# Attention phase, tensor-engine instruction order: transposes, projection, weight work and probability-value matmuls re-placed within each key tile

A Trainium2 kernel in raw Bass, reviewed for correctness before it was run.

## The reference

~~~python
import numpy as np
import jax
import jax.numpy as jnp
def _softmax(x, axis=-1):
    return jax.nn.softmax(x, axis=axis)
def _gelu(x):
    return jax.nn.gelu(x, approximate=True)
def _silu(x):
    return jax.nn.silu(x)
def _sigmoid(x):
    return jax.nn.sigmoid(x)
def _layernorm(x, axis=-1, eps=1e-05):
    m = jnp.mean(x, axis=axis, keepdims=True)
    v = jnp.var(x, axis=axis, keepdims=True)
    return (x - m) / jnp.sqrt(v + eps)
def _scatter_add(tgt, idx, src, axis=0):
    return tgt.at[idx].add(src)
def _segment_sum(src, seg, n):
    return jax.ops.segment_sum(src, seg, n)
kernel_name = 'mk_flamingo_gated_d1_seqx_r4_95a286'
def setup_inputs(seed: int=0):
    np.random.seed(seed)
    _w = jnp.asarray
    def _rec_inputs():
        import jax
        import jax.numpy as jnp
        _rk = jax.random.key(seed)
        x = 7.22e-05 + 1 * jax.random.normal(jax.random.fold_in(_rk, 1), (8, 512, 256), jnp.float32)
        _lenS = 512 - jax.random.randint(jax.random.fold_in(_rk, 7), (8,), 0, max(1, 512 // 4) + 1, jnp.int32)
        _lenS2 = 512 - jax.random.randint(jax.random.fold_in(_rk, 8), (8,), 0, max(1, 512 // 4) + 1, jnp.int32)
        _ctx_1024P = jax.random.normal(jax.random.fold_in(_rk, 11), (8, 16, 256), jnp.float32)
        _ctx_1024c = jax.random.dirichlet(jax.random.fold_in(_rk, 511), 0.3 * jnp.ones((16,), jnp.float32), (8, 512))
        _ctx_1024t = jnp.einsum('bsk,bkd->bsd', _ctx_1024c, _ctx_1024P)
        _ctx_1024t = _ctx_1024t * jax.lax.rsqrt(jnp.mean(jnp.square(_ctx_1024t)) + 1e-12) * 0.953939
        ctx_1024 = 4.13588e-05 + 0.999923 * (_ctx_1024t + 0.3 * jax.random.normal(jax.random.fold_in(_rk, 611), (8, 512, 256), jnp.float32))
        _g = jax.random.normal(jax.random.fold_in(_rk, 9001), (2, 1), jnp.float32)
        _g = jnp.sign(_g) * jnp.maximum(jnp.abs(_g), 1.0) + (_g == 0) * 1.0
        g_xattn = _g[0]
        g_ffn = _g[1]
        return (x, ctx_1024, g_xattn, g_ffn)
    x, ctx_1024, g_xattn, g_ffn = _rec_inputs()
    def _L0_xattn_setup():
        import jax, jax.numpy as jnp
        import numpy as np
        D_MODEL = 256
        NUM_HEADS = 16
        HEAD_DIM = D_MODEL // NUM_HEADS
        MAX_SEQ = 128
        def rope_tables(seq_len, dim):
            inv_freq = 1.0 / 10000.0 ** (jnp.arange(0, dim, 2, dtype=jnp.float32) / dim)
            t = jnp.arange(seq_len, dtype=jnp.float32)
            freqs = jnp.einsum('i,j->ij', t, inv_freq)
            emb = jnp.concatenate([freqs, freqs], axis=-1)
            return (jnp.cos(emb), jnp.sin(emb))
        def rotate_half(x):
            x1, x2 = jnp.split(x, 2, axis=-1)
            return jnp.concatenate([-x2, x1], axis=-1)
        key = jax.random.key(seed)
        ks = jax.random.split(key, 12)
        B, S, D = (16, 128, D_MODEL)
        s = 1.0 / np.sqrt(D)
        inp = {'query': jax.random.normal(ks[0], (B, S, D), jnp.float32), 'key': jax.random.normal(ks[1], (B, S, D), jnp.float32), 'value': jax.random.normal(ks[2], (B, S, D), jnp.float32), 'Wq': jax.random.normal(ks[3], (D, D), jnp.float32) * s, 'bq': jnp.zeros((D,), jnp.float32), 'Wk': jax.random.normal(ks[4], (D, D), jnp.float32) * s, 'bk': jnp.zeros((D,), jnp.float32), 'Wv': jax.random.normal(ks[5], (D, D), jnp.float32) * s, 'bv': jnp.zeros((D,), jnp.float32), 'Wo': jax.random.normal(ks[6], (D, D), jnp.float32) * s, 'bo': jnp.zeros((D,), jnp.float32)}
        return inp
    _L0_xattn_all = _L0_xattn_setup()
    _L0_xattn_in = {k: v for k, v in _L0_xattn_all.items() if k in ('Wq', 'bq', 'Wk', 'bk', 'Wv', 'bv', 'Wo', 'bo')}
    del _L0_xattn_all
    def _L0_ffn_setup():
        import jax, jax.numpy as jnp
        import numpy as np
        QMAX = 127.0
        def _ste_round(v):
            return v + jax.lax.stop_gradient(jnp.round(v) - v)
        def _act_fake_quant(x, clip_factor):
            scale = jax.nn.sigmoid(clip_factor) * jnp.max(jnp.abs(x)) / QMAX
            return jnp.clip(_ste_round(x / scale), -QMAX - 1.0, QMAX) * scale
        def _weight_fake_quant(w):
            scale = jnp.max(jnp.abs(w), axis=1, keepdims=True) / QMAX
            return jnp.clip(_ste_round(w / scale), -QMAX - 1.0, QMAX) * scale
        key = jax.random.key(seed)
        k1, k2, k3, k4 = jax.random.split(key, 4)
        B, S, H, I = (8, 2048, 256, 704)
        return {'x': jax.random.normal(k1, (B, S, H), dtype=jnp.float32), 'clip_x': jnp.full((1,), 4.0, dtype=jnp.float32), 'clip_down': jnp.full((1,), 4.0, dtype=jnp.float32), 'w_gate': jax.random.normal(k2, (I, H), dtype=jnp.float32) * 0.02, 'w_up': jax.random.normal(k3, (I, H), dtype=jnp.float32) * 0.02, 'w_down': jax.random.normal(k4, (H, I), dtype=jnp.float32) * 0.02}
    _L0_ffn_all = _L0_ffn_setup()
    _L0_ffn_in = {k: v for k, v in _L0_ffn_all.items() if k in ('clip_x', 'clip_down', 'w_gate', 'w_up', 'w_down')}
    del _L0_ffn_all
    return {'x': x, 'ctx_1024': ctx_1024, 'g_xattn': g_xattn, 'g_ffn': g_ffn, 'L0_xattn_Wq': _L0_xattn_in['Wq'], 'L0_xattn_bq': _L0_xattn_in['bq'], 'L0_xattn_Wk': _L0_xattn_in['Wk'], 'L0_xattn_bk': _L0_xattn_in['bk'], 'L0_xattn_Wv': _L0_xattn_in['Wv'], 'L0_xattn_bv': _L0_xattn_in['bv'], 'L0_xattn_Wo': _L0_xattn_in['Wo'], 'L0_xattn_bo': _L0_xattn_in['bo'], 'L0_ffn_clip_x': _L0_ffn_in['clip_x'], 'L0_ffn_clip_down': _L0_ffn_in['clip_down'], 'L0_ffn_w_gate': _L0_ffn_in['w_gate'], 'L0_ffn_w_up': _L0_ffn_in['w_up'], 'L0_ffn_w_down': _L0_ffn_in['w_down']}
def reference(x, ctx_1024, g_xattn, g_ffn, L0_xattn_Wq, L0_xattn_bq, L0_xattn_Wk, L0_xattn_bk, L0_xattn_Wv, L0_xattn_bv, L0_xattn_Wo, L0_xattn_bo, L0_ffn_clip_x, L0_ffn_clip_down, L0_ffn_w_gate, L0_ffn_w_up, L0_ffn_w_down):
    import jax
    import jax.numpy as jnp
    def _L0_xattn_ref(query, key, value, Wq, bq, Wk, bk, Wv, bv, Wo, bo):
        import jax, jax.numpy as jnp
        import numpy as np
        D_MODEL = 256
        NUM_HEADS = 16
        HEAD_DIM = D_MODEL // NUM_HEADS
        MAX_SEQ = 128
        def rope_tables(seq_len, dim):
            inv_freq = 1.0 / 10000.0 ** (jnp.arange(0, dim, 2, dtype=jnp.float32) / dim)
            t = jnp.arange(seq_len, dtype=jnp.float32)
            freqs = jnp.einsum('i,j->ij', t, inv_freq)
            emb = jnp.concatenate([freqs, freqs], axis=-1)
            return (jnp.cos(emb), jnp.sin(emb))
        def rotate_half(x):
            x1, x2 = jnp.split(x, 2, axis=-1)
            return jnp.concatenate([-x2, x1], axis=-1)
        B, S, D = query.shape
        H, Hd = (NUM_HEADS, HEAD_DIM)
        scale = Hd ** (-0.5)
        def proj(x, W, b):
            y = jnp.einsum('bsd,ed->bse', x, W) + b
            return y.reshape(B, S, H, Hd).transpose(0, 2, 1, 3)
        q = proj(query, Wq, bq)
        k = proj(key, Wk, bk)
        v = proj(value, Wv, bv)
        cos, sin = rope_tables(S, Hd)
        cos = cos[None, None]
        sin = sin[None, None]
        q = q * cos + rotate_half(q) * sin
        k = k * cos + rotate_half(k) * sin
        attn = jnp.einsum('bhqd,bhkd->bhqk', q, k) * scale
        attn_w = jax.nn.softmax(attn, axis=-1)
        out = jnp.einsum('bhqk,bhkd->bhqd', attn_w, v)
        out = out.transpose(0, 2, 1, 3).reshape(B, S, D)
        out = jnp.einsum('bsd,ed->bse', out, Wo) + bo
        return out
    def _L0_ffn_ref(x, clip_x, clip_down, w_gate, w_up, w_down):
        import jax, jax.numpy as jnp
        import numpy as np
        QMAX = 127.0
        def _ste_round(v):
            return v + jax.lax.stop_gradient(jnp.round(v) - v)
        def _act_fake_quant(x, clip_factor):
            scale = jax.nn.sigmoid(clip_factor) * jnp.max(jnp.abs(x)) / QMAX
            return jnp.clip(_ste_round(x / scale), -QMAX - 1.0, QMAX) * scale
        def _weight_fake_quant(w):
            scale = jnp.max(jnp.abs(w), axis=1, keepdims=True) / QMAX
            return jnp.clip(_ste_round(w / scale), -QMAX - 1.0, QMAX) * scale
        xq = _act_fake_quant(x, clip_x[0])
        gate = jnp.einsum('bsh,ih->bsi', xq, _weight_fake_quant(w_gate))
        up = jnp.einsum('bsh,ih->bsi', xq, _weight_fake_quant(w_up))
        h = _act_fake_quant(jax.nn.silu(gate) * up, clip_down[0])
        return jnp.einsum('bsi,hi->bsh', h, _weight_fake_quant(w_down))
    x = x + jnp.tanh(g_xattn[0]) * _L0_xattn_ref(_layernorm(x, axis=-1), ctx_1024, ctx_1024, L0_xattn_Wq, L0_xattn_bq, L0_xattn_Wk, L0_xattn_bk, L0_xattn_Wv, L0_xattn_bv, L0_xattn_Wo, L0_xattn_bo)
    x = x + jnp.tanh(g_ffn[0]) * _L0_ffn_ref(_layernorm(x, axis=-1), L0_ffn_clip_x, L0_ffn_clip_down, L0_ffn_w_gate, L0_ffn_w_up, L0_ffn_w_down)
    return x
_drawn_inputs = setup_inputs
def setup_inputs(seed=0):
    import zlib
    import numpy as np
    out = dict(_drawn_inputs(seed))
    spreads = {'L0_xattn_bq': (0.0, 0.673),
     'L0_xattn_bk': (0.0, 0.8),
     'L0_xattn_bv': (0.0, 0.1),
     'L0_xattn_bo': (0.0, 0.1)}
    factors = {}
    for name, (base, spread) in spreads.items():
        noise = np.random.default_rng([zlib.crc32(name.encode()), seed]).standard_normal(out[name].shape)
        drawn = base * np.exp(spread * noise) if base else spread * noise
        out[name] = jnp.asarray(drawn.astype(out[name].dtype))
    for name, factor in factors.items():
        out[name] = (out[name] * factor).astype(out[name].dtype)
    return out
~~~

## The kernel before

This version passed the check below.

Parts that the change does not touch are left out, as marked.

~~~python
from contextlib import ExitStack
import numpy as np
import concourse.bass as bass
from concourse import mybir
F32 = mybir.dt.float32
BF16 = mybir.dt.bfloat16
ALU = mybir.AluOpType
ACT = mybir.ActivationFunctionType
AX = mybir.AxisListType
B, S, D = 8, 512, 256
H, HD = 16, 16
INNER = 704
P = 128
NT = B * S // P
TPB = S // P
KC = D // P
HPU = 4
UPB = H // HPU
NU = B * UPB
TERMS_Q = (0, 0, 0, 1, 1, 2)
TERMS_K = (0, 1, 2, 0, 1, 0)
NTERM = len(TERMS_Q)
ROWS = NTERM * HD
MROWS = 2
EPS = 1e-5
QMAX = 127.0
MAGIC = 12582912.0
SCALE = HD ** -0.5
NI = INNER // P
REST = INNER - NI * P
NIC = NI + 1
NROW = 2 * NIC + KC * NIC * P // D
PAIRS = NT // 8
SLOTS = 2 * NI + 1
DMA = 16
# ... lines 36 to 41 left out
def wait_if(eng, sem, value):
    if not isinstance(value, int) or value > 0:
        eng.wait_ge(sem, value)
def is_first(b):
    return isinstance(b, int) and b == 0
def beyond_second(b):
    return not isinstance(b, int) or b >= 2
def is_last(b):
    return isinstance(b, int) and b == B - 1
def build(nc, a, scratch, out_dram):
    top = ExitStack()
    with top:
        def sb(stack, name, shape, dt=F32):
            return stack.enter_context(nc.sbuf_tensor(name, shape, dt))
        def ps(stack, name, shape, dt=F32):
            return stack.enter_context(nc.psum_tensor(name, shape, dt))
        def sem(name):
            return top.enter_context(nc.semaphore(name))
        X = sb(top, "X", [P, NT, D])
        V = sb(top, "V", [P, NT, D])
# ... lines 62 to 79 left out
        WD = NROW - KC
# ... lines 81 to 85 left out
        LN_CONST = (0.5, 0.25, 1.0 / D, EPS, -0.5)
# ... lines 87 to 92 left out
        LN_STEPS = 9
# ... lines 94 to 127 left out
        NLOAD = 2 * NTERM * DMA
# ... lines 129 to 187 left out
        NSTORE = 3 * DMA
        def behind(T, n):
            return not isinstance(T, int) or T >= n
        def pe_tile(pe, T, b, i, tail):
            r = i % 2
            if not tail:
# ... lines 194 to 200 left out
                if i % 2 == 0:
                    pe.wait_ge(ctx_in[hf], DMA * (b + 1))
                if is_first(T):
                    pe.wait_ge(kv_in, DMA)
                if behind(T, 2):
# ... lines 206 to 209 left out
                if behind(T, 2):
                    pe.wait_ge(rot_ready, T - 1)
                if is_first(T):
                    pe.wait_ge(b_ready, 3)
                nc.tensor.matmul(qk_ps[r][:], onesb[:], b_parts[:], start=True, stop=False, skip_group_check=True)
# ... lines 215 to 217 left out
                pe.wait_ge(xnT_ready, T + 1)
                if is_first(T):
                    pe.wait_ge(q_in, 2 * DMA)
                for c in range(KC):
# ... lines 222 to 257 left out
        def dve_tile(dve, T, i, tail):
            r = i % 2
            if not (tail or is_first(T)):
                x_normalise(dve, T, r)
            if behind(T, 1) and tail < 2:
# ... lines 263 to 300 left out
        CONSTS = 6
        with nc.Block() as block:
            @block.sync
            def _(sp):
# ... lines 305 to 309 left out
                def body(b, unit=None):
                    for hf in range(2):
                        if not is_first(b):
                            sp.wait_ge(qk_ready, TPB * (b - 1) + 2 * hf + 2)
                            sp.dma_start(ctx[hf][:], ctx_v[:, :, bass.ds(b * S + hf * 2 * P, 2 * P)]).then_inc(ctx_in[hf], DMA)
                            store(sp, b - 1, hf)
                        if unit is not None:
                            load_unit(sp, 0, unit, (hf,))
                        elif hf == 0 and not is_first(b):
                            sp.wait_ge(x_in, DMA * (b + 1))
                            load_x(b + 2, x_in)
# ... lines 321 to 366 left out
            def _(dve):
# ... lines 368 to 371 left out
                def body(b):
                    dve.wait_ge(ln_ready[0], b + 1)
                    for i in range(TPB):
                        dve_tile(dve, TPB * b + i, i, 0)
                        if not is_last(b):
                            if i == 0:
                                dve.wait_ge(x_in, DMA * (b + 1))
                            if i < 2:
                                statistics(b + 1, i)
                            if i == 2:
                                ln_moments(nc.vector, dve, 0, b + 1)
                            if i == 3 and not is_first(b):
                                dve.wait_ge(late_in, 11 * DMA)
                                nc.vector.tensor_reduce(wmax[:, bass.ds(2 * (b - 1), 2)], wf[:, bass.ds(2 * (b - 1), 2), :], op=ALU.max,
# ... lines 386 to 427 left out
            def _(pool):
                def body(b):
                    for i in range(TPB):
                        pool_tile(pool, TPB * b + i, i, 0)
                        if i == 2 and not is_last(b):
                            ln_power(pool, 0, b + 1)
                nc.gpsimd.memset(b_raw[:], 0.0).then_inc(b_zero, 1)
# ... lines 435 to 441 left out
                                            pattern=[[-1, P]], channel_multiplier=1).then_inc(const_ready, 1)
                ln_power(pool, 0, 0)
                pool.wait_ge(ln_ready[0], 1)
                for g in range(UPB):
                    last = nc.gpsimd.memset(k6[g][ROWS:ROWS + MROWS, :, :], 1.0)
                last.then_inc(const_ready, 1)
                pool.wait_ge(const_ready, CONSTS + 1)
                over_batches(pool, body, B, True)
        psA.close()
        stA.close()
        stB = ExitStack()
        prob = [sb(stB, f"prob{i}", [P, HPU, S]) for i in range(2)]
        v_u = [sb(stB, f"v_u{i}", [P, TPB, HPU, 32]) for i in range(2)]
        negm = [sb(stB, f"negm{i}", [P, HPU * TPB]) for i in range(2)]
        msplit = [sb(stB, f"msplit{i}", [P, 2, HPU * TPB], BF16) for i in range(2)]
        mrow = [sb(stB, f"mrow{i}", [2 * HPU * TPB, P], BF16) for i in range(2)]
        oT = sb(stB, "oT", [P, S])
        recip = sb(stB, "recip", [P, TPB, HPU])
        attn = sb(stB, "attn", [P, TPB, D])
        attnT = sb(stB, "attnT", [P, 2, 2, KC, P])
        diag = sb(stB, "diag", [P, KC, P])
        psB = ExitStack()
        mx_ps = [ps(psB, f"mx_ps{i}", [P, S]) for i in range(2)]
        misc_ps = ps(psB, "misc_ps", [P, 512])
        pv_ps = ps(psB, "pv_ps", [P, S])
        mx_ps.append(ps(psB, "mx_ps2", [P, S]))
        st_ps = [ps(psB, f"st_ps{i}", [P, S]) for i in range(3)]
        mrow_in = [sem(f"mrow_in{g}") for g in range(UPB)]
        st_ready = sem("st_ready")
        exp_done = sem("exp_done")
        pv_done = sem("pv_done")
        mx_ready = sem("mx_ready")
        mx_read = sem("mx_read")
        msplit_step = sem("msplit_step")
        msplit_ready = sem("msplit_ready")
        maxT_ready = sem("maxT_ready")
        mrow_ready = sem("mrow_ready")
        outT_ready = sem("outT_ready")
        atT_ready = sem("atT_ready")
        attnT_ready = sem("attnT_ready")
        wo_ready = sem("wo_ready")
        oT_ready = sem("oT_ready")
        v_unit = sem("v_unit")
        recip_ready = sem("recip_ready")
        attn_ready = sem("attn_ready")
        xb_ready = sem("xb_ready")
        x1_ready = sem("x1_ready")
        xn_done = sem("xn_done")
        xn_step = sem("xn_step")
        w_int = sem("w_int")
        wT_ready = sem("wT_ready")
        wT_kept = sem("wT_kept")
        diag_ready = sem("diag_ready")
        ds_ready = sem("ds_ready")
        ds_read = sem("ds_read")
        bv_ready = sem("bv_ready")
        woT_ready = sem("woT_ready")
        wobv_ready = sem("wobv_ready")
        bo_ready = sem("bo_ready")
        v_blank = sem("v_blank")
        def bank(i):
            return i % 3 if i < 15 else 1
        def wait_bank_read(eng, read, u, i):
            n = 16 * u + i
            back = {0: 4, 1: 2, 2: 4, 15: 2}.get(i, 3)
            if not isinstance(n, int) or n >= back:
                eng.wait_ge(read, n - back + 1)
        NWT = 5
        mx_bf = [m[:].bitcast(BF16).rearrange("p (n q) -> p n q", q=P) for m in mx_ps]
        tail_ps = [mx_ps[1][:], mx_ps[2][:]]
        def is_tail(b):
            return isinstance(b, int) and b == B
        with nc.Block() as block:
            @block.sync
            def _(sp):
                def max_rows(n, g):
                    sp.wait_ge(mrow_ready, n + 1)
                    for i in range(MROWS):
                        sp.dma_start(q6[g][ROWS + i:ROWS + i + 1, :, :].rearrange("o h (t p) -> o (h t) p", p=P),
                                     mrow[g % 2][i * HPU * TPB:(i + 1) * HPU * TPB, :]).then_inc(mrow_in[g], DMA)
                def body(b):
                    for g in range(UPB):
                        u = UPB * b + g
                        nb, ng = (b + 1, g - 1) if g else (b, 3)
                        if not (is_last(b) and g):
                            if not (is_first(b) and g == 0):
                                sp.wait_ge(st_ready, 16 * u)
                            load_unit(sp, nb, ng)
                        if not (is_last(b) and g == 3):
                            max_rows(u + 1, (g + 1) % UPB)
                store(sp, B - 1, 0)
                load_unit(sp, 0, 2)
                store(sp, B - 1, 1)
                max_rows(0, 0)
                for hf in range(2):
                    sp.wait_ge(stored[hf], B * NSTORE)
                over_batches(sp, body, B, True)
            @block.tensor
            def _(pe):
                def max_taken(b, g):
                    pe.wait_ge(mrow_ready, UPB * b + g + 2)
                def scores(b, g, kt, h):
                    u, i = UPB * b + g, HPU * kt + h
                    wait_bank_read(pe, exp_done, u, i)
                    nc.tensor.matmul(st_ps[bank(i)][:], k6[g][:, h, kt * P:(kt + 1) * P], q6[g][:, h, :], start=True, stop=True).then_inc(st_ready, 1)
                def query_scores(b, g, h, qt):
                    i = TPB * h + qt
                    wait_bank_read(pe, mx_read, UPB * b + g, i)
                    nc.tensor.matmul(mx_ps[bank(i)][:], q6[g][0:ROWS, h, qt * P:(qt + 1) * P], k6[g][0:ROWS, h, :],
                                     start=True, stop=True).then_inc(mx_ready, 1)
                def weigh(b, g, kt):
                    u = UPB * b + g
                    pe.wait_ge(exp_done, 16 * u + HPU * (kt + 1))
                    if kt == 0:
                        pe.wait_ge(v_unit, u + 1)
                        if not (is_first(b) and g == 0):
                            pe.wait_ge(oT_ready, u)
                    for h in range(HPU):
                        last = nc.tensor.matmul(pv_ps[32 * h:32 * h + 32, :], v_u[g % 2][:, kt, h, :], prob[kt % 2][:, h, :],
                                                start=(kt == 0), stop=(kt == TPB - 1))
                    last.then_inc(pv_done, 1)
                def max_transpose(b, g):
                    u = UPB * b + g
                    pe.wait_ge(msplit_ready, u + 2)
                    if is_first(b) and g < 2:
                        wait_if(pe, mrow_ready, u + 1)
                    else:
                        pe.wait_ge(attn_ready, u - 1)
                    nc.tensor.transpose(misc_ps[0:2 * HPU * TPB, 0:P // 2].bitcast(BF16),
                                        msplit[(g + 1) % 2][:].rearrange("p n c -> p (n c)"), identb[:]).then_inc(maxT_ready, 1)
                jobs = [wfq[:, w * NIC + i, c * P:(c + 1) * P] for w in range(2) for c in range(KC) for i in range(NIC)]
                jobs += [wdq[:, c, i * P:(i + 1) * P] for i in range(NIC) for c in range(KC)]
                def weight_transpose(n):
                    pe.wait_ge(w_int, 1)
                    pe.wait_ge(mx_read, 16 * NU)
                    wait_if(pe, wT_kept, n - 1)
                    for i, src in enumerate(jobs[8 * n:8 * n + 8]):
                        last = nc.tensor.transpose(mx_bf[n % 2][:, i, :], src, identb[:])
                    last.then_inc(wT_ready, 1)
                def down_scales():
                    pe.wait_ge(diag_ready, KC)
                    pe.wait_ge(wT_kept, 4)
                    for c in range(KC):
                        last = nc.tensor.matmul(mx_ps[1][:, c * P:(c + 1) * P], onesf[:], diag[:, c, :], start=True, stop=True, skip_group_check=True)
                    last.then_inc(ds_ready, 1)
                def out_transpose(b, g):
                    u = UPB * b + g
                    if is_tail(b):
                        pe.wait_ge(attn_ready, u - 1)
                    elif g == 0 or is_first(b):
                        max_taken(b, g)
                    elif g == 1:
                        pe.wait_ge(attnT_ready, 2 * b)
                    else:
                        pe.wait_ge(x1_ready, 2 * (b - 1) + g - 1)
                    pe.wait_ge(oT_ready, u)
                    for t in range(TPB):
                        last = nc.tensor.transpose(misc_ps[:, t * P:(t + 1) * P], oT[:, t * P:(t + 1) * P], ident[:])
                    last.then_inc(outT_ready, 1)
                def attn_transpose(b, hf):
                    dst = misc_ps
                    if is_tail(b) and hf:
                        dst = mx_ps[0]
                        pe.wait_ge(wT_kept, NWT)
                    elif hf:
                        pe.wait_ge(attnT_ready, 2 * (b - 1) + 1)
                    elif not is_tail(b):
                        max_taken(b, 1)
                    pe.wait_ge(attn_ready, UPB * b)
                    for t in range(2):
                        for c in range(KC):
                            at = (2 * t + c) * P
                            last = nc.tensor.transpose(dst[:, at:at + P], attn[:, 2 * hf + t, c * P:(c + 1) * P], ident[:])
                    last.then_inc(atT_ready, 1)
                def project(b, hf):
                    dst = misc_ps
                    pe.wait_ge(attnT_ready, 2 * (b - 1) + hf + 1)
                    if is_tail(b):
                        dst = tail_ps[hf]
                        pe.wait_ge(ds_read, 1)
                    elif is_last(b) and hf:
                        pe.wait_ge(attn_ready, UPB * b + 2)
                    else:
                        max_taken(b, 2 + hf)
                    pe.wait_ge(woT_ready, 1)
                    for t in range(2):
                        for c in range(KC):
                            last = nc.tensor.matmul(dst[:, t * D:(t + 1) * D], attnT[:, hf, t, c, :], woT[:, c, :],
                                                    start=(c == 0), stop=(c == KC - 1), skip_group_check=True)
                    last.then_inc(wo_ready, 1)
                def body(b):
                    for g in range(UPB):
                        u = UPB * b + g
                        mb, mg = (b, g + 2) if g < 2 else (b + 1, g - 2)
                        ahead = not (is_last(b) and g >= 2)
                        if ahead:
                            pe.wait_ge(unit_in[mg], NLOAD * (mb + 1))
                        pe.wait_ge(mrow_in[g], MROWS * DMA * (b + 1))
                        for kt in range(TPB):
                            for h in range(HPU):
                                scores(b, g, kt, h)
                                if h == HPU - 1:
                                    if kt:
                                        weigh(b, g, kt - 1)
                                    elif not (is_first(b) and g == 0):
                                        weigh(*((b, g - 1) if g else (b - 1, 3)), 3)
                                if ahead:
                                    query_scores(mb, mg, kt, h)
                            if is_last(b) and g >= 2 and 4 * (g - 2) + kt < NWT:
                                weight_transpose(4 * (g - 2) + kt)
                            if is_last(b) and g == 3 and kt == 1:
                                down_scales()
                            if kt == 0 and not (is_last(b) and g == 3):
                                max_transpose(b, g)
                            if not is_first(b):
                                if kt == 1 and g >= 2:
                                    project(b, g - 2)
                                if kt in (1, 2) and g == 1:
                                    attn_transpose(b, kt - 1)
                            if kt == 3 and not (is_first(b) and g == 0):
                                out_transpose(b, g)
                for g in range(2):
                    pe.wait_ge(unit_in[g], NLOAD)
                    for h in range(HPU):
                        for qt in range(TPB):
                            query_scores(0, g, h, qt)
                            if g == 0 and h == 0 and qt == 3:
                                pe_tile(pe, NT, B, 0, True)
                            if g == 0 and h == 2 and qt == 3:
                                pe.wait_ge(bv_ready, KC)
                                for c in range(KC):
                                    last = nc.tensor.matmul(misc_ps[:, 0:D], bv_rep[:, c, :], wo_raw[:, c, :], start=(c == 0), stop=(c == KC - 1))
                                last.then_inc(wobv_ready, 1)
                            if g and h == 0 and qt == 3:
                                pe.wait_ge(bo_ready, 1)
                                max_transpose(0, -1)
                over_batches(pe, body, B, True)
                weigh(B - 1, 3, 3)
                out_transpose(B, 0)
                for hf in range(2):
                    attn_transpose(B, hf)
                for hf in range(2):
                    project(B, hf)
            @block.scalar
            def _(act):
                def exps(b, g, kt, hs):
                    s = TPB * (UPB * b + g) + kt
                    for h in hs:
                        act.wait_ge(st_ready, HPU * s + h + 1)
                        if h == 0 and not (is_first(b) and g == 0 and kt < 2):
                            act.wait_ge(pv_done, s - 1)
                        nc.scalar.activation(prob[kt % 2][:, h, :], st_ps[bank(HPU * kt + h)][:], ACT.Exp, scale=SCALE).then_inc(exp_done, 1)
                def take_max(b, g):
                    act.wait_ge(maxT_ready, UPB * b + g + 2)
                    nc.scalar.activation(mrow[(g + 1) % 2][:], misc_ps[0:2 * HPU * TPB, 0:P // 2].bitcast(BF16), ACT.Copy).then_inc(mrow_ready, 1)
                def take_out(b, g):
                    u = UPB * b + g
                    act.wait_ge(pv_done, TPB * u)
                    if not (is_first(b) and g <= 1):
                        act.wait_ge(outT_ready, u - 1)
                    nc.scalar.activation(oT[:], pv_ps[:], ACT.Copy).then_inc(oT_ready, 1)
                def take_attn(b, hf):
                    act.wait_ge(atT_ready, 2 * (b - 1) + hf + 1)
                    src = mx_ps[0] if is_tail(b) and hf else misc_ps
                    nc.scalar.activation(attnT[:, hf].rearrange("p t c q -> p (t c q)"), src[:], ACT.Copy).then_inc(attnT_ready, 1)
                def body(b):
                    for g in range(UPB):
                        for kt in range(TPB):
                            if kt == 1 and not (is_first(b) and g == 0):
                                take_out(b, g)
                            exps(b, g, kt, (0, 1))
                            if kt == 1 and not (is_last(b) and g == 3):
                                take_max(b, g)
                            if kt >= 2 and g == 1 and not is_first(b):
                                take_attn(b, kt - 2)
                            exps(b, g, kt, (2, 3))
                act_tile(act, NT, B, 0, 1)
                act_tile(act, NT + 1, B, 1, 2)
                take_max(0, -1)
                over_batches(act, body, B, True)
                take_out(B, 0)
                for hf in range(2):
                    take_attn(B, hf)
            @block.vector
            def _(dve):
                def maxima(b, g, h, qts):
                    for qt in qts:
                        n = 16 * (UPB * b + g) + 4 * h + qt
                        dve.wait_ge(mx_ready, n + 1)
                        nc.vector.tensor_reduce(negm[g % 2][:, h * TPB + qt:h * TPB + qt + 1], mx_ps[bank(TPB * h + qt)][:], op=ALU.max,
                                                axis=AX.X, negate=True).then_inc(mx_read, 1)
                def normalise(b, g):
                    n = UPB * b + g - 1
                    dve.wait_ge(outT_ready, n)
                    src = misc_ps[:].rearrange("p (t h e) -> p t h e", t=TPB, h=HPU)
                    nc.vector.reciprocal(recip[:], src[:, :, :, HD]).then_inc(recip_ready, 1)
                    dve.wait_ge(recip_ready, n)
                    og = (g - 2) % UPB
                    dst = attn[:, :, og * HPU * HD:(og + 1) * HPU * HD].rearrange("p t (h d) -> p t h d", d=HD)
                    nc.vector.tensor_tensor(dst, src[:, :, :, 0:HD], recip[:].unsqueeze(3).broadcast_to([P, TPB, HPU, HD]), ALU.mult)\
                        .then_inc(attn_ready, 1)
                def residual(b, hf):
                    dve.wait_ge(wo_ready, 2 * (b - 1) + hf + 1)
                    dve.wait_ge(xb_ready, b)
                    xt = X[:, bass.ds(TPB * (b - 1) + 2 * hf, 2), :]
                    src = tail_ps[hf] if is_tail(b) else misc_ps[:]
                    nc.vector.tensor_tensor(xt, src.rearrange("p (t d) -> p t d", t=2), xt, ALU.add).then_inc(x1_ready, 1)
                def x1_statistics(b, hf):
                    dve.wait_ge(x1_ready, 2 * (b - 1) + hf + 1)
                    for t in range(2):
                        T = TPB * (b - 1) + 2 * hf + t
                        nc.vector.bn_stats(stats[:, bass.ds(T, 1), :].rearrange("p o s -> p (o s)"),
                                           X[:, bass.ds(T, 1), :].rearrange("p o d -> p (o d)")).then_inc(stats_ready[1], 1)
                def x1_normalise(b):
                    dve.wait_ge(ln_ready[1], b + 1)
                    for t in range(TPB):
                        T = TPB * b + t
                        nc.vector.tensor_scalar(V[:, bass.ds(T, 1), :].rearrange("p o d -> p (o d)"), X[:, bass.ds(T, 1), :].rearrange("p o d -> p (o d)"),
                                                mean[:, bass.ds(T, 1)], rstd[:, bass.ds(T, 1)], ALU.subtract, ALU.mult).then_inc(xn_done, 1)
                def x1_largest(b):
                    dve.wait_ge(xn_done, TPB * (b + 1))
                    nc.vector.tensor_reduce(xmax[:, bass.ds(b, 1)], V[:, bass.ds(TPB * b, TPB), :], op=ALU.max, axis=AX.XY, apply_absolute_value=True)
                def body(b):
                    for g in range(UPB):
                        mb, mg = (b, g + 2) if g < 2 else (b + 1, g - 2)
                        ahead = not (is_last(b) and g >= 2)
                        for kt in range(TPB):
                            if ahead:
                                maxima(mb, mg, kt, (0, 1))
                            if kt == 0 and not (is_first(b) and g < 2):
                                normalise(b, g)
                            if kt == 2 and g >= 2 and not is_first(b):
                                residual(b, g - 2)
                            if ahead:
                                maxima(mb, mg, kt, (2, 3))
                            if kt == 3 and g >= 2 and not is_first(b):
                                x1_statistics(b, g - 2)
                            if g == 1 and kt == 2 and beyond_second(b):
                                x1_largest(b - 2)
                            if is_last(b) and g >= 2 and 4 * (g - 2) + kt < NWT:
                                keep_weights(4 * (g - 2) + kt)
                            if is_last(b) and g == 3 and kt == 1:
                                dve.wait_ge(ds_ready, 1)
                                nc.vector.tensor_scalar(dscale[:], mx_ps[1][:, 0:D], tanhg[:, 1:2], None, ALU.mult).then_inc(ds_read, 1)
                pieces = [(wgT[:].rearrange("p c (i q) -> p (c i) q", q=P), 0, 12), (wuT[:].rearrange("p c (i q) -> p (c i) q", q=P), 12, 24),
                          (wdT[:].rearrange("p i (c q) -> p (i c) q", q=P), 24, 36)]
                def keep_weights(n):
                    dve.wait_ge(wT_ready, n + 1)
                    for dst, lo, hi in pieces:
                        s0, s1 = max(lo, 8 * n), min(hi, 8 * n + 8)
                        if s0 < s1:
                            last = nc.vector.tensor_copy(dst[:, s0 - lo:s1 - lo, :], mx_bf[n % 2][:, s0 - 8 * n:s1 - 8 * n, :])
                    last.then_inc(wT_kept, 1)
                dve_tile(dve, NT, 0, 1)
                for h in range(HPU):
                    maxima(0, 0, h, range(TPB))
                    if h == 1:
                        dve_tile(dve, NT + 1, 1, 2)
                dve.wait_ge(wobv_ready, 1)
                nc.vector.tensor_tensor(bo_b[:], misc_ps[:, 0:D], bo_raw[:], ALU.add).then_inc(bo_ready, 1)
                for h in range(HPU):
                    maxima(0, 1, h, range(TPB))
                dve.wait_ge(bo_ready, 1)
                nc.vector.tensor_scalar(bo_b[:], bo_b[:], tanhg[:, 0:1], None, ALU.mult).then_inc(bo_ready, 1)
                body(0)
                body(1)
                with dve.Fori(2, B - 1) as b:
                    body(b)
                body(B - 1)
                normalise(B, 0)
                normalise(B, 1)
                x1_normalise(B - 2)
                x1_largest(B - 2)
                for hf in range(2):
                    residual(B, hf)
                    x1_statistics(B, hf)
                ln_moments(nc.vector, dve, 1, B - 1)
                x1_normalise(B - 1)
                x1_largest(B - 1)
            @block.gpsimd
            def _(pool):
                for c in range(KC):
                    nc.gpsimd.tensor_tensor(bv_rep[:, c, :], onesf[:], bv_col[:, c:c + 1].broadcast_to([P, P]), ALU.mult).then_inc(bv_ready, 1)
                pool_tile(pool, NT, 0, 1)
                pool_tile(pool, NT + 1, 1, 2)
                for i in range(2):
                    nc.gpsimd.memset(v_u[i][:, :, :, HD:32], 0.0).then_inc(v_blank, 1)
                pool.wait_ge(v_blank, 2)
                for i in range(2):
                    nc.gpsimd.memset(v_u[i][:, :, :, HD:HD + 1], 1.0).then_inc(v_blank, 1)
                def split_max(b, g):
                    u = UPB * b + g
                    pool.wait_ge(mx_read, 16 * u + 16)
                    if not (is_first(b) and g < 2):
                        pool.wait_ge(maxT_ready, u - 1)
                    nc.gpsimd.tensor_tensor(msplit[g % 2][:, 0, :], negm[g % 2][:], onesf[:, 0:HPU * TPB], ALU.mult).then_inc(msplit_step, 1)
                    pool.wait_ge(msplit_step, u + 1)
                    nc.gpsimd.tensor_tensor(msplit[g % 2][:, 1, :], negm[g % 2][:], msplit[g % 2][:, 0, :], ALU.subtract).then_inc(msplit_ready, 1)
                def unit_values(b, g):
                    u = UPB * b + g
                    if not (is_first(b) and g < 2):
                        pool.wait_ge(pv_done, TPB * (u - 1))
                    src = V[:, bass.ds(TPB * b, TPB), g * HPU * HD:(g + 1) * HPU * HD].rearrange("p t (h d) -> p t h d", d=HD)
                    nc.gpsimd.tensor_copy(v_u[g % 2][:, :, :, 0:HD], src).then_inc(v_unit, 1)
                def body(b):
                    for g in range(UPB):
                        if not (is_last(b) and g == 3):
                            nb, ng = (b, g + 1) if g < 3 else (b + 1, 0)
                            split_max(nb, ng)
                            unit_values(nb, ng)
                        if g == 0 and beyond_second(b):
                            ln_moments(nc.gpsimd, pool, 1, b - 2)
                            ln_power(pool, 1, b - 2)
                            x1_normalise(b - 2)
                        if g == 2:
                            for t in range(TPB):
                                xt = X[:, bass.ds(TPB * b + t, 1), :].rearrange("p o d -> p (o d)")
                                last = nc.gpsimd.tensor_tensor(xt, xt, bo_b[:], ALU.add)
                            last.then_inc(xb_ready, 1)
                def x1_normalise(b):
                    pool.wait_ge(ln_ready[1], b + 1)
# ... lines 863 to 901 left out
        GR, UR, UBR = 3, 4, 3
# ... lines 903 to 926 left out
        SLOT = [(0, c) for c in range(NI)] + [(None, NI)] + [(1, c) for c in range(NI)]
        BY_POOL = (0, 2, 4, 6, 8, 9)
        NPOOL = len(BY_POOL)
        NDVE = SLOTS - NPOOL
        LAG = 3
# ... lines 932 to 950 left out
        with nc.Block() as block:
# ... lines 952 to 1027 left out
            def _(dve):
# ... lines 1029 to 1049 left out
                PREPARE = ((2, clip_above, 0), (3, clip_below, 0), (6, scale_chunk, 1), (8, clip_above, 1), (9, clip_below, 1))
# ... lines 1051 to 1109 left out
        GROUPS = [(s, min(s + 2, SLOTS)) for s in range(0, SLOTS, 2)]
        NG = len(GROUPS)
# ... lines 1112 to 1117 left out
        BY_DVE = (1, 3)
# ... lines 1119 to 1233 left out
def kernel(x, ctx_1024, g_xattn, g_ffn, L0_xattn_Wq, L0_xattn_bq, L0_xattn_Wk, L0_xattn_bk, L0_xattn_Wv, L0_xattn_bv,
# ... lines 1235 to 1247 left out
    for name, value in flat.items():
        value = np.ascontiguousarray(value)
        arrays[f"in_{name}"] = value
        aps[name] = nc.dram_tensor(f"in_{name}", value.shape, mybir.dt.from_np(value.dtype), kind="ExternalInput").ap()
    scratch = nc.dram_tensor("qk_parts", (3, 4, P, B * S), BF16, kind="Internal").ap()
    out = nc.dram_tensor("out", (B * S, D), F32, kind="ExternalOutput").ap()
# ... lines 1254 to 1257 left out
~~~

## The change

The tensor engine's attention loop previously issued all four score matmuls of a key tile and then its side work: the maximum, output, attention and weight transposes, the down-scale matmul and the output projection. The change issues that side work between the second and third heads, so that the other engines get its results about half a tile earlier. It also puts the probability-value matmuls of the previous key tile ahead of the fourth head's scores. No arithmetic, semaphore or buffer is changed, only the issue order on one queue.

~~~diff
--- before.py
+++ after.py
@@ -638,29 +638,30 @@
                             pe.wait_ge(unit_in[mg], NLOAD * (mb + 1))
                         pe.wait_ge(mrow_in[g], MROWS * DMA * (b + 1))
                         for kt in range(TPB):
                             for h in range(HPU):
-                                scores(b, g, kt, h)
+                                if h == 2:
+                                    if is_last(b) and g >= 2 and 4 * (g - 2) + kt < NWT:
+                                        weight_transpose(4 * (g - 2) + kt)
+                                    if is_last(b) and g == 3 and kt == 1:
+                                        down_scales()
+                                    if kt == 0 and not (is_last(b) and g == 3):
+                                        max_transpose(b, g)
+                                    if not is_first(b):
+                                        if kt == 1 and g >= 2:
+                                            project(b, g - 2)
+                                        if kt in (1, 2) and g == 1:
+                                            attn_transpose(b, kt - 1)
+                                    if kt == 3 and not (is_first(b) and g == 0):
+                                        out_transpose(b, g)
                                 if h == HPU - 1:
                                     if kt:
                                         weigh(b, g, kt - 1)
                                     elif not (is_first(b) and g == 0):
                                         weigh(*((b, g - 1) if g else (b - 1, 3)), 3)
+                                scores(b, g, kt, h)
                                 if ahead:
                                     query_scores(mb, mg, kt, h)
-                            if is_last(b) and g >= 2 and 4 * (g - 2) + kt < NWT:
-                                weight_transpose(4 * (g - 2) + kt)
-                            if is_last(b) and g == 3 and kt == 1:
-                                down_scales()
-                            if kt == 0 and not (is_last(b) and g == 3):
-                                max_transpose(b, g)
-                            if not is_first(b):
-                                if kt == 1 and g >= 2:
-                                    project(b, g - 2)
-                                if kt in (1, 2) and g == 1:
-                                    attn_transpose(b, kt - 1)
-                            if kt == 3 and not (is_first(b) and g == 0):
-                                out_transpose(b, g)
                 for g in range(2):
                     pe.wait_ge(unit_in[g], NLOAD)
                     for h in range(HPU):
                         for qt in range(TPB):
~~~

## The check

The check is the build for the chip, then a run in the instruction-level simulator with its race detector on. The run must end, and the outputs must be finite and agree with the reference within bounds. The ways it can end:

A. it passes
B. a data race: two accesses to the same memory (SBUF, PSUM or DRAM) that nothing orders, a PSUM bank conflict among them
C. a semaphore race: a wait that different increments can meet, or an increment or clear that is not ordered with a wait and can change what the wait sees
D. deadlock or hang: instructions wait on each other for ever, whether the build finds the cycle, the simulator stops, or the run times out
E. NaN or inf turns up in an output or on the way
F. wrong values: finite, but they differ from the reference by more than the check allows
G. a read of memory that was never written or still holds another tile's data, or an access out of bounds
H. the build refuses the kernel: no space, an operand or instruction that the hardware rules do not allow, or a check of the builder such as low-precision accumulation
I. the chip stops the program with an error

## The review, before the run

Only the tensor queue changes. The question is whether any wait now standing before `scores(kt,2)`, `scores(kt,3)`, the last two `query_scores` or `weigh` needs something those later instructions produce. Below, u = 4b+g.

**Scalar engine against the moved work.** Its order per tile is `exps (0,1)`, then `take_max` or `take_attn`, then `exps (2,3)`. Only heads 0 and 1 are scored before the moved block.
- - kt=1: `attn_transpose(b,0)` and `project` wait `mrow_ready >= u+2` (but for the last batch's g=3, where `project` waits on `attn_ready`). `take_max` needs `exps(1,0..1)` and `maxT_ready` from kt=0. `exps(1,0)` needs `pv_done >= 4u`, met by the `weigh` at kt=0, h=3.
- kt=2: `attn_transpose(b,1)` waits for `take_attn(b,0)`, which follows `exps(2,0..1)`. That needs `pv_done >= 4u+1`, from the `weigh` at kt=1.
- kt=3: for g=1, `out_transpose` waits `attnT_ready >= 2b`. `take_attn(b,1)` follows `exps(3,0..1)`, which needs `pv_done >= 4u+2`, from the `weigh` at kt=2.

Each chain ends before the new position. A position one head earlier would block.

**Vector engine.** `max_transpose` waits `attn_ready >= u-1`, that is `normalise(b,g)`, which follows `maxima(mb, mg, 0, (0, 1))`. Those two query scores are issued at h=0 and h=1, and `outT_ready >= u-1` comes from the previous unit. `out_transpose` for g>=2 waits on `residual`, which runs at kt=2 behind query scores 0 and 1 of that tile.

**`weigh` before `scores(kt,3)`.** It waits `exp_done >= 16u+4kt`. The score after it already waits 16u+4kt+1 (i=4kt+3, back 3; for i=15, back 2, it waits 16u+14). So its exp wait is never the stricter one. At kt=1 it also needs `oT_ready >= u`; `take_out` is first in the scalar engine's kt=1 and needs `pv_done >= 4u`, already issued. `v_unit >= u+1` needs `pv_done >= 4(u-1)`.

**Pool.** `split_max(u+1)` comes before `unit_values(u+1)`. The latter waits `pv_done >= 4u`, the `weigh` now placed after `max_transpose`. `max_transpose` needs only the former, so there is no cycle.

**Weight work, last batch.** `weight_transpose(0)` at g=2, kt=0 waits `mx_read` 512, complete after g=1. The `wT_kept` waits of 1, 2 and 3 are met by earlier tiles. `down_scales` needs `wT_kept >= 4`, from g=2, kt=3.

The least trusted place is `pe.wait_ge(w_int, 1)`, whose producer is in omitted Pool lines. If Pool raised it only after `body(B-1)`, it would stand behind `unit_values(7,3)`, which waits `pv_done >= 120`. That is `weigh(29,3)`, now issued after this wait, so the two would lock. The visible `body` holds no quantisation. Placing it that late would already have stalled the earlier version at this wait, so an earlier place is more likely.

**PSUM.**
- `misc_ps`: its users keep their order, and each still waits for the previous reader (`max_taken`, `attnT_ready`, `x1_ready`, `attn_ready`).
- `st_ps`, `mx_ps`: sequence and `wait_bank_read` are unchanged.
- `pv_ps`: its accumulation keeps its order and has its own bank, so no `start` of the moved work clears its bits under the bank-wide rule of the Trainium skill's "PSUM — Partial Sum Buffer" page. The kt=0 overwrite is behind `oT_ready`.

**SBUF reuse.**
- `prob`: guarded by `pv_done >= s-1`.
- `oT`: guarded by `outT_ready`.
- `attn`: `normalise(b,2)` waits for `out_transpose(b,1)`, still behind both attention transposes.
- `msplit`, `mrow`, `negm`: their chains run through earlier units and remain.
- `q6`/`k6` reloads: gated on `st_ready >= 16u`, with the same total.

**Counts and edges.** Every increment happens as often as before, with one producing engine per semaphore that the tensor queue raises. In batch 0, `max_transpose(0,0)` waits `mrow_ready >= 1` from the prologue, and g=0 skips the kt=0 `weigh` and `out_transpose` as before. The tail after the loop is untouched.

**Numerics, shapes, initial writes.** Operands and accumulation order are the same.

A 87%, B 3%, C 1%, D 7%, E 0.5%, F 0.5%, G 0.5%, H 0.3%, I 0.2%.

Forecast: A

## The result

The version passed the check.

## An earlier try

An earlier version of this change deadlocked:

~~~text
DeadlockException: Deadlock detected!
simulate(): machine quiescent with 60 timeline(s) still parked — deadlock:
  core 0 I-1085: parked on SemWait { wait: SyncWait { sync_type: semaphore, id: 155, ant_name: Some("mrow_ready"), wait_mode: sem_ge_imm, wait_value: Some(4), wait_reg: None }, receive_overhead_ns: 0 }
  core 0 I-1580: parked on DeviceAcquire { device: Engine { engine: PE, component: WAIT_STAGE }, role: OTHER, parts: DeviceParts { mask: 65535, mode: 0 } }
  core 0 I-1580: parked on SemWait { wait: SyncWait { sync_type: semaphore, id: 163, ant_name: Some("attn_ready"), wait_mode: sem_ge_imm, wait_value: Some(1), wait_reg: None }, receive_overhead_ns: 29 }
  core 0 I-1582: parked on DeviceAcquire { device: Engine { engine: PE, component: WAIT_STAGE }, role: OTHER, parts: DeviceParts { mask: 65535, mode: 0 } }
  core 0 I-1584: parked on DeviceAcquire { device: Engine { engine: PE, component: WAIT_STAGE }, role: OTHER, parts: DeviceParts { mask: 65535, mode: 0 } }
  core 0 I-1586: parked on DeviceAcquire { device: Engine { engine: PE, component: WAIT_STAGE }, role: OTHER, parts: DeviceParts { mask: 65535, mode: 0 } }
[cut]
~~~

From that version to this one:

~~~diff
--- before.py
+++ after.py
@@ -633,19 +633,19 @@
                     for g in range(UPB):
                         u = UPB * b + g
                         mb, mg = (b, g + 2) if g < 2 else (b + 1, g - 2)
                         ahead = not (is_last(b) and g >= 2)
                         if ahead:
                             pe.wait_ge(unit_in[mg], NLOAD * (mb + 1))
                         pe.wait_ge(mrow_in[g], MROWS * DMA * (b + 1))
                         for kt in range(TPB):
                             for h in range(HPU):
-                                if h == 1:
+                                if h == 2:
                                     if is_last(b) and g >= 2 and 4 * (g - 2) + kt < NWT:
                                         weight_transpose(4 * (g - 2) + kt)
                                     if is_last(b) and g == 3 and kt == 1:
                                         down_scales()
                                     if kt == 0 and not (is_last(b) and g == 3):
                                         max_transpose(b, g)
                                     if not is_first(b):
                                         if kt == 1 and g >= 2:
                                             project(b, g - 2)
~~~

## Which parts matter

Each of these was run through the same check:

- the change without its part at lines 642 to 642 (from `scores(b, g, kt, h)`) of the kernel before: failed with a data race ("PsumBankConflict: PSUM bank conflict (core 0): Activation READ(st_ps0) and the earlier PE WRITE(st_ps0) both use PSUM bank 5, partitions 0-31, and nothing orders them: the earlier instruction is PE instruction #453 and engine Activation is only synchronized with PE instructions through #452. Two engines may not access one 2048-byte PSUM bank within the same 32-partition quadrant at the same time, reads included and whether or not their bytes overlap (here partitions 0-127 on PE and 0-127 on Activation): the bank is one single-ported RAM per partition and")
- the change without its part at lines 648 to 662 (from `if ahead:`) of the kernel before: deadlocked ("DeadlockException: Deadlock detected! / simulate(): machine quiescent with 26 timeline(s) still parked — deadlock: /   core 0 I-1053: parked on SemWait { wait: SyncWait { sync_type: semaphore, id: 155, ant_name: Some("mrow_ready"), wait_mode: sem_ge_imm, wait_value: Some(2), wait_reg: None }, receive_overhead_ns: 0 }")

## Why

The change lives on one in-order queue. For deadlock, the question is whether any wait that now stands earlier needs something that the tensor queue issues only later.

**Vector chain, on which the earlier try stopped.** `max_transpose(b, g)` waits `pe.wait_ge(attn_ready, u - 1)` for each unit from u=2 to u=30; the last unit has no such call. The holder is `normalise(b, g)`. On the vector queue, where `ahead` holds, it stands behind `maxima(mb, mg, kt, (0, 1))`, which needs query scores 0 and 1 of that tile. With `if h == 2:` the tensor queue has issued both, at h=0 and h=1, before it waits.

The earlier try had `if h == 1:`. Then query score 1 stands behind the wait. In batch 0, g=2, u is 2 and the wait is for 1. The vector queue is in `maxima(1, 0, 0, (0, 1))`, waiting for the second score, with `normalise(0, 2)` after it. The report prints a park on `attn_ready` with value 1, and in the printed code only this `max_transpose` asks for that value. The park on `mrow_ready` 4 fits `max_rows(3, 3)` on the sync queue. The fourth increment is `take_max(0, 2)`, which needs that same transpose.

**Scalar chain.** At kt=1, `project` (but for the last batch's g=3, which waits on `attn_ready`) and `attn_transpose(b, 0)` wait for `take_max`, which follows `exps(b, g, kt, (0, 1))`. Those need scores 0 and 1 of the tile, already issued at h=2. They also need `pv_done >= s - 1 = 4u`, met by the `weigh` at kt=0. The waits at kt=2 (`take_attn(b, 0)`) and kt=3 (`take_attn(b, 1)` for g=1) have the same form, with `pv_done` 4u+1 and 4u+2. At h=1 score 1 would be missing here too, but the earlier try stopped in batch 0, where neither `project` nor `attn_transpose` runs.

**Pool.** At kt=0 `max_transpose` now comes before `weigh(u-1, 3)`. Pool calls `split_max(nb, ng)` before `unit_values(nb, ng)`. Only the second waits for that `weigh`, through `pv_done >= 4u`. With the two calls swapped, the tensor queue would wait on `msplit_ready` for Pool, and Pool on `pv_done` for a later `weigh`. This is not run.

**`weigh` before `scores(kt, 3)`.** It waits `exp_done >= 16u + 4kt`. The score behind it already waits 16u+4kt+1, or 16u+14 at kt=3. No new dependence on the exponentials arises. This move was not run apart from the rest.

**PSUM and counts.** Users of `misc_ps` keep their order and their waits. Every increment happens as often as before. The race detector reported nothing on the full version.

**The two partial runs** test half-edits, not placement.
- Without the part at line 642, the old `scores` call stays and the new one is added, so each score is issued twice and the side work never. `st_ready` lets the scalar engine read after the first write, and the second write meets that read. This is the reported conflict on `st_ps0`.
- Without the part at lines 648 to 662, no score is issued in `body`. The exponentials never start, so `take_max(0, 0)` is never reached and `mrow_ready` stays at 1. The tensor queue would stop at `weigh(0, 0, 0)`, so the park on 2 fits `max_rows(1, 1)`.

**Not settled.** No run shows whether the new order is faster. The line that raises `w_int` is left out; the pass shows only that it comes in time.

## On a chip

The pass says nothing of speed, which is the purpose of the change, and no chip run is shown. The order argument carries over as far as the tensor queue keeps its order: the Trainium skill's "TensorE: Matmul & The Clock Gate" page says that matmuls start and complete in program order and that only weight loads are pulled ahead.

## The review in hindsight

The forecast was right. What decided it was asking, for each moved wait, how many heads' scores and query scores stand before it. The key line is "Those two query scores are issued at h=0 and h=1", set against `maxima(mb, mg, 0, (0, 1))`.

The sentence "A position one head earlier would block" is what the earlier try showed. It stands under the scalar chains, where it holds too, since score 1 of the tile would be missing. The reported park is on `attn_ready` 1, the vector chain of the next paragraph, in a batch where `project` and `attn_transpose` do not run. The sentence was right as it stands; the run met the vector chain first, for which the review did not repeat it.

The place named as least trusted, `w_int`, was a fair doubt over an unseen producer. That `max_transpose` behind `maxima` has no spare head either could have been named from the printed code.

## What to carry to other kernels

When work moves earlier on an in-order queue, list for each of its waits the producer on the other engine and everything that producer's own queue does first. Then check that all inputs to that prefix are issued before the new position. Consumers that take results in groups, such as `(0, 1)`, can bound how early the work may stand: here h=2 passed and h=1 deadlocked. This check is about deadlock; reuse of shared buffers needs its own. Where a call is moved rather than added, check that it is issued exactly once, since a doubled score gave a PSUM conflict and missing scores gave a deadlock.
